# A change to a kernel

A Trainium2 kernel in raw Bass. Each change is traced through the code before it is run; then its result is given, and at the end why.

## The inputs

From the reference program:

~~~python
kernel_name = 'mk_flamingo_gated_d1_seqx_r8_6d6b5d'
~~~

The reference program's inputs, by name, type and shape:

~~~text
x: float32 [4, 256, 256]
ctx_1024: float32 [4, 256, 128]
g_xattn: float32 [1]
g_ffn: float32 [1]
L0_xattn_Wq: float32 [128, 128]
L0_xattn_bq: float32 [128]
L0_xattn_Wk: float32 [128, 128]
L0_xattn_bk: float32 [128]
L0_ffn_rw1: float32 [256, 128]
L0_ffn_rw2: float32 [128, 8]
L0_ffn_w1: float32 [8, 256, 1024]
L0_ffn_b1: float32 [8, 1024]
L0_ffn_w2: float32 [8, 1024, 256]
L0_ffn_b2: float32 [8, 256]
~~~

## The kernel

This version passes the check below. Parts that the changes do not touch are left out, as marked.

~~~python
import concourse.bass as bass
from concourse import mybir
from contextlib import ExitStack
P = 128
B, L, D = 4, 256, 256
C = 128
TOK = B * L
T = TOK // P
N_EXP, HID, TOPK = 8, 1024, 2
DC = D // P
HC = HID // P
RH = 128
# ... lines 13 to 20 left out
QPE = 4
QUARTERS = QPE * N_EXP
# ... lines 23 to 27 left out
C_ID, C_UP, C_IOTA = 0, P, 2 * P
# ... lines 29 to 32 left out
C_TOK = C_BLK + BLOCKS
# ... lines 34 to 36 left out
def flamingo_moe_kernel(nc, x, ctx_in, g_x, g_f, Wq, bq, Wk, bk, rw1, rw2, w1, b1, w2, b2, consts, out):
# ... lines 38 to 42 left out
    with ctx:
        def sb(name, shape, dt):
            return ctx.enter_context(nc.sbuf_tensor(name, shape, dt))
        def sem(name):
            return ctx.enter_context(nc.semaphore(name))
        x_table = nc.dram_tensor("x_table", [ROWS_X, 2 * D], F16, kind="Internal").ap()
        y_table = nc.dram_tensor("y_table", [ROWS_Y, D], F32, kind="Internal").ap()
        w_hi = sb("w_hi", [P, QUARTERS, QW], F16)
        w_lo = sb("w_lo", [P, QUARTERS, QW], BF16)
        filler = w_hi[:, QUARTERS - 1, 0:512]
# ... lines 53 to 56 left out
        FETCH_SLOT = QUARTERS % RING
        w1f = stage[:, FETCH_SLOT:FETCH_SLOT + 4, :].rearrange("p (u h) n -> p u h n", u=2)
        w1f_hi = [w1f[:, u, 0, :].bitcast(F16).rearrange("p (d n) -> p d n", d=DC) for u in range(2)]
        w1f_lo = [w1f[:, u, 1, :].bitcast(BF16).rearrange("p (d n) -> p d n", d=DC) for u in range(2)]
        y_in = stage[:, :, :].rearrange("p a (b n) -> p (a b) n", n=D)
        cst = sb("cst", [P, C_ALL], F32)
        xs = sb("xs", [P, T, D], F32)
        lnx = sb("lnx", [P, T, D], F32)
        cf = sb("cf", [P, T, C], F32)
        cfT = sb("cfT", [P, TOK], F32)
        qT = sb("qT", [P, TOK], F32)
        kT = sb("kT", [P, TOK], F32)
        prob = sb("prob", [P, 2, 2, L], F32)
        probT = sb("probT", [P, 2, 2, L], F32)
        lnT = sb("lnT", [P, 2, 2, L], F32)
# ... lines 72 to 78 stand in the diff
        wqkT = lnx_flat[:, 3 * D:3 * D + 2 * C].rearrange("p (a n) -> p a n", a=2)
        xT_of = [lnT[:, 0, :, :], lnT[:, 1, :, :]] + [
            lnx_flat[:, 2 * D * b:2 * D * b + 2 * D].rearrange("p (c n) -> p c n", c=2) for b in (2, 3)]
        diag = qT[:, :].rearrange("p (b j n) -> p b j n", b=B, j=2)
        cf_flat = cf[:, :, :].rearrange("p t n -> p (t n)")
        prob_of = [prob[:, 0, :, :], prob[:, 1, :, :]] + [
            cf_flat[:, 2 * L * u:2 * L * u + 2 * L].rearrange("p (j n) -> p j n", j=2) for u in range(2)]
        b1r_s = sb("b1r_s", [HC * N_EXP, P], F32)
        b1r = b1r_s[:, :]
        rw1_s = sb("rw1_s", [P, DC, RH], F32)
        rw2_s = sb("rw2_s", [P, N_EXP], F32)
        b1T = sb("b1T", [P, HC * N_EXP], F32)
# ... lines 91 to 114 left out
        wprod = qT[:, 4 * L - 4 * TE:4 * L - 2 * TE].rearrange("p (k t e) -> p k t e", k=TOPK, t=T)
        dcat = qT[:, 4 * L - 2 * TE:4 * L].rearrange("p (k t e) -> p k t e", k=TOPK, t=T)
# ... lines 117 to 119 left out
        E16 = sb("E16", [P, TOPK, T, N_EXP], F16)
# ... lines 121 to 132 left out
        Etok = sb("Etok", [P, TOPK, T, N_EXP], F16)
# ... lines 134 to 149 left out
        warm = sb("warm", [P, 3], F32)
        z = sb("z", [P, T], F32)
        wk = sb("wk", [P, TOPK, T], F32)
        act_f = sb("act_f", [P, TOPK, N_EXP], F32)
        cat = sb("cat", [P, T, CAT], F32)
        catT = kT[0:CAT, :]
        xg = probT[:, :, :, :].rearrange("p a b n -> p (a b n)").bitcast(F16).rearrange(
            "p (u n) -> p u n", u=4)
        xT = cfT[:, 0:2 * D].bitcast(F16).rearrange("p (u n) -> p u n", u=2)
        h_hi = cf[:, :, :].rearrange("p t n -> p (t n)").bitcast(F16).rearrange(
            "p (u c n) -> p u c n", u=2, c=HC)
        h_lo = lnT[:, :, :, :].rearrange("p a b n -> p (a b n)").bitcast(BF16).rearrange(
# ... lines 162 to 167 stand in the diff
        at = 3 * TE
        pick = scratch[:, at:at + TOPK * T].rearrange("p (k t) -> p k t", k=TOPK)
        slot, r_i = [scratch[:, at + n * TOPK * T:at + (n + 1) * TOPK * T].bitcast(I32) for n in (1, 2)]
        r_f = scratch[:, at + 3 * TOPK * T:at + 4 * TOPK * T]
        second = scratch[:, 4 * TE:5 * TE].rearrange("p (t e) -> p t e", t=T)
        sprod = scratch[:, 6 * TE:8 * TE].rearrange("p (k t e) -> p k t e", k=TOPK, t=T)
        rest = lnx_flat[:, 4 * D:4 * D + 8 * TE]
        ge = rest[:, 0:TE].rearrange("p (a b) -> p a b", a=N_EXP)
        ltc = rest[:, TE:TE + N_EXP * (N_EXP + 1)].rearrange("p (a b) -> p a b", a=N_EXP)
        slotb = rest[:, 3 * TE:4 * TE].rearrange("p (t e) -> p t e", t=T)
        rprod = rest[:, 4 * TE:6 * TE].rearrange("p (k t e) -> p k t e", k=TOPK, t=T)
        rslot, blk_i = [rest[:, 6 * TE + n * TOPK * T:6 * TE + (n + 1) * TOPK * T].bitcast(I32) for n in range(2)]
        ident = cst[:, C_ID:C_ID + P]
# ... lines 181 to 185 left out
        tokp1 = cst[:, C_TOK:C_TOK + TOPK * T].rearrange("p (k t) -> p k t", k=TOPK)
        dcode = cst[:, C_DUM:C_DUM + N_EXP]
        in_cst, in_ctx, in_wqk, in_bqk, in_gate = [
            sem(n) for n in ("in_cst", "in_ctx", "in_wqk", "in_bqk", "in_gate")]
        in_x = [sem("in_x0"), sem("in_x1")]
        in_router, in_bias = sem("in_router"), sem("in_bias")
        in_w = [sem(f"in_w{r}") for r in range(RING)]
        hi_ready, lo_pool, lo_dve = sem("hi_ready"), sem("lo_pool"), sem("lo_dve")
        v_step = sem("v_step")
        small_ready, zero_ready, zero_sent = sem("small_ready"), sem("zero_ready"), sem("zero_sent")
        var_ready, std_ready = sem("var_ready"), sem("std_ready")
        tg_ready = sem("tg_ready")
        tr_w, tr_ctx = sem("tr_w"), sem("tr_ctx")
        wT_ready, ctxT_a, ctxT_v = sem("wT_ready"), sem("ctxT_a"), sem("ctxT_v")
        q_done, k_done, q_ready, k_ready = sem("q_done"), sem("k_done"), sem("q_ready"), sem("k_ready")
        energy, max_ready, exp_ready, prob_ready = sem("energy"), sem("max_ready"), sem("exp_ready"), sem("prob_ready")
# ... lines 202 to 208 stand in the diff
            sem(n) for n in ("choice_ready", "counted", "onehot_ready", "rest_ready", "codes_done", "index_ready",
                             "eb_ready")]
        yidx_ready = sem("yidx_ready")
        elg_ready, hh_ready, hi_pool = sem("elg_ready"), sem("hh_ready"), sem("hi_pool")
        w1_fetched = [sem("w1_fetched0"), sem("w1_fetched1")]
        gcol_ready, ycol_ready = sem("gcol_ready"), sem("ycol_ready")
        gathered = [sem(f"gathered{s}") for s in range(4)]
        used_ready = sem("used_ready")
        scattered = [sem(f"scattered{s}") for s in range(4)]
        tr_x, xT_ready, h_done, gelu_done, h_ready, y_done, y_ready = [
            sem(n) for n in ("tr_x", "xT_ready", "h_done", "gelu_done", "h_ready", "y_done", "y_ready")]
# ... lines 220 to 227 stand in the diff
        def by_dve(q):
            return q in DVE_QUARTERS
        def low_done(q):
            mine = [k for k in range(q + 1) if by_dve(k) == by_dve(q)]
            return (lo_dve if by_dve(q) else lo_pool), len(mine)
        def wait_weights(engine, q):
            for dve in (False, True):
                mine = [k for k in range(q + 1) if by_dve(k) == dve]
                if mine:
                    engine.wait_ge(*low_done(mine[-1]))
        JN = BLOCKS // 2
        LEAST = (TOPK * TOK + N_EXP + P - 1) // P
# ... lines 240 to 261 left out
        def slot_free(engine, i, u):
            if not static(i):
                engine.wait_ge(scattered[u], 8 * (i - u) - 32)
            elif i >= 4:
# ... lines 266 to 272 left out
        def _(sp):
            sp.dma_start(cst[:, :], consts).then_inc(in_cst, 16)
            sp.dma_start(cf[:, :, :], ctx_in.rearrange("b (p j) c -> p b j c", p=P)).then_inc(in_ctx, 16)
            for h in range(2):
                sp.dma_start(xs[:, 4 * h:4 * h + 4, :],
                             x[2 * h:2 * h + 2, :, :].rearrange("b (p j) n -> p b j n", p=P)).then_inc(in_x[h], 16)
            sp.dma_start(b1r, b1.rearrange("e (c p) -> (e c) p", p=P)).then_inc(in_bias, 16)
            sp.dma_start(rw1_s[:, :, :], rw1.rearrange("(d p) n -> p d n", p=P)).then_inc(in_router, 16)
            sp.dma_start(rw2_s[:, :], rw2).then_inc(in_router, 16)
            for q in range(QUARTERS):
                if q >= RING:
                    sp.wait_ge(*high_done(q - RING))
                    sp.wait_ge(*low_done(q - RING))
                e, half = q // QPE, q % 2
                if q % QPE < 2:
                    src = w1[e, P * half:P * half + P, :]
                    dst = stage[:, q % RING, :]
                else:
                    src = w2[e, HID // 2 * half:HID // 2 * (half + 1), :].rearrange("(c p) n -> p c n", p=P)
                    dst = stage[:, q % RING, :].rearrange("p (c n) -> p c n", n=D)
                sp.dma_start(dst, src).then_inc(in_w[q % RING], 16)
            sp.wait_ge(zero_ready, 3)
            sp.dma_start(cb[N_EXP:2 * N_EXP, :], b2).then_inc(in_cb, 16)
            def fetch_w1(j, u):
                e = sp.value_load(eb[0:1, bass.ds(2 * j + u, 1)], min_val=0, max_val=N_EXP - 1)
                if not isinstance(j, int) or j > JS:
                    sp.wait_ge(h_done, 4 * j + 2 * u - 2)
                for h in range(2):
# ... lines 301 to 307 stand in the diff
            jl, odd = last_pair(sp), odd_blocks(sp)
            with sp.Fori(JS + 1, JN - 1) as j:
                with sp.If(j < jl):
                    for u in range(2):
                        fetch_w1(j, u)
            for u in range(2):
                fetch_w1(jl, u)
            for i in range(JS, NS):
                sp.wait_ge(*scattered_by(i, i % 2))
            sp.dma_start(cb[0:N_EXP, :], y_table[ZERO_TOKEN:ZERO_TOKEN + N_EXP, :]).then_inc(in_cb, 16)
            sp.wait_ge(scattered[0], 16 * jl - 16)
            sp.wait_ge(scattered[1], 16 * odd - 32)
            for q in range(T // 2):
                for k in range(TOPK):
                    r0 = 1 + k * SECOND + 2 * q * P
                    sp.dma_start(y_in[:, k * T + 2 * q:k * T + 2 * q + 2, :],
                                 y_table[r0:r0 + 2 * P, :].rearrange("(p t) n -> p t n", p=P)
                                 ).then_inc(in_y[k][q], 16)
            for q in range(T // 2):
                sp.wait_ge(out_ready, 2 * q + 2)
                sp.dma_start(out.rearrange("b (p j) n -> p b j n", p=P)[:, q, :, :],
                             y_in[:, 2 * q:2 * q + 2, :]).then_inc(out_sent, 16)
            sp.wait_ge(out_sent, 16 * (T // 2))
        @block.gpsimd
        def _(pool):
            wait = pool.wait_ge
            def lows(a, b):
                for q in range(a, b):
                    if by_dve(q):
                        continue
                    wait(*high_done(q))
                    for n in range(0, QW, PIECE):
                        last = nc.gpsimd.tensor_tensor(out=w_lo[:, q, n:n + PIECE], in0=stage[:, q % RING, n:n + PIECE],
                                                       in1=w_hi[:, q, n:n + PIECE], op=ALU.subtract)
                    last.then_inc(lo_pool, 1)
            def own(a, b):
                for q in range(a, b):
                    wait(in_w[q % RING], 16 * (q // RING + 1))
                    nc.gpsimd.tensor_copy(w_hi[:, q, :], stage[:, q % RING, :]).then_inc(hi_pool, 1)
                    lows(q, q + 1)
# ... lines 348 to 366 left out
            def refill(i, u, freed, landed):
                wait(tr_x, freed + 1)
                wait(gathered[xg_slot(i, u)], landed)
                gather(i, u)
            def put(i, u):
                slot_free(pool, i, u)
                if static(i):
                    rows = yidx[:, i:i + 1]
                else:
                    nc.gpsimd.tensor_copy(ycol[:, u:u + 1], yidx[:, bass.ds(i, 1)]).then_inc(ycol_ready, 1)
                    wait(ycol_ready, i - NS + 1)
                    rows = ycol[:, u:u + 1]
                wait(y_ready, i + 1)
                hold(i if static(i) else NS + u)
                nc.gpsimd.indirect_dma_start(
# ... lines 382 to 422 stand in the diff
                    refill(2 * j + 2 + u, u, 2 * j + u, 16 * (j - 1))
                    put(2 * j - 2 + u, u)
            pool.wait_ge(used_ready, 1)
            jl, used = last_pair(pool), used_blocks(pool)
            pair(JS)
            with pool.Fori(JS + 1, JN - 1) as j:
                with pool.If(j < jl):
                    pair(j)
            for u in range(2):
                put(2 * jl - 2 + u, u)
            put(2 * jl, 0)
            with pool.If(2 * jl + 1 < used):
                put(2 * jl + 1, 1)
        @block.scalar
        def _(act):
# ... lines 438 to 443 left out
            def high(a, b):
                for q in range(a, b):
                    act.wait_ge(in_w[q % RING], 16 * (q // RING + 1))
                    nc.scalar.activation(w_hi[:, q, :], stage[:, q % RING, :], ACT.Copy).then_inc(hi_ready, 1)
# ... lines 448 to 454 left out
            def project(h):
                act.wait_ge(q_done, h + 1)
                nc.scalar.activation(qT[:, 512 * h:512 * h + 512], bank[3 + h][:, :], ACT.Identity,
# ... lines 458 to 462 left out
            def exps(b):
                act.wait_ge(max_ready, b + 1)
                for j in range(2):
                    nc.scalar.activation(prob_of[b][:, j, :], bank[e_bank[b]][:, L * j:L * j + L], ACT.Exp, bias=nmax[:, 2 * b + j:2 * b + j + 1],
# ... lines 467 to 471 left out
                nc.scalar.activation(probT[:, b % 2, :, :], bank[e_bank[b]][:, :].rearrange("p (c n) -> p c n", c=2),
                                     ACT.Copy).then_inc(probT_ready, 1)
            def lnT_copy(b):
                act.wait_ge(tr_ln, b + 1)
                nc.scalar.activation(xT_of[b], bank[3 + b][:, :].rearrange("p (c n) -> p c n", c=2),
                                     ACT.Copy).then_inc(lnT_a, 1)
            def xnT_copy(b):
                act.wait_ge(tr_xn, b + 1)
                if b >= 2:
                    act.wait_ge(rh_done, b - 1)
                nc.scalar.activation(xnT[:, b % 2, :, :], bank[e_bank[b]][:, :].rearrange("p (c n) -> p c n", c=2),
# ... lines 483 to 491 stand in the diff
                    act.wait_ge(mixed, b + 1)
                nc.scalar.activation(split[b][:, :, 0:D], lnx[:, 2 * b:2 * b + 2, :], ACT.Copy).then_inc(high_ready, 1)
            def send(b):
                act.wait_ge(split_ready, b + 1)
                act.dma_start(x_table[1 + L * b:1 + L * b + L, :].rearrange("(p j) n -> p j n", p=P),
                              split[b][:, :, :]).then_inc(table_sent[b % 2], 16)
            def deviation(n, out, var):
                act.wait_ge(var_ready, n)
                nc.scalar.activation(out, var, ACT.Sqrt, bias=eps[:, :]).then_inc(std_ready, 1)
            def second_deviation(b):
                deviation(b + 3, rstd2[:, 2 * b:2 * b + 2], mv2[:, 2 * b:2 * b + 2, 1])
            act.wait_ge(in_bqk, 32)
            project(0)
            deviation(1, rstd[:, 0:4], mv[:, 0:4, 1])
            nc.scalar.activation(warm[:, 1:2], eps[:, :], ACT.Exp)
            act.wait_ge(in_gate, 32)
            nc.scalar.activation(tg[:, :], gate[:, :], ACT.Tanh).then_inc(tg_ready, 1)
            exps(0)
            project(1)
            exps(1)
            probT_copy(0)
            exps(2)
            exps(3)
            probT_copy(1)
            deviation(2, rstd[:, 4:T], mv[:, 4:T, 1])
# ... lines 517 to 552 stand in the diff
                    cc = 4 * half + c
                    bias = b1T[:, e * HC + cc:e * HC + cc + 1] if isinstance(e, int) else b1T[:, bass.ds(e * HC + cc, 1)]
                    h = bank[(0 if u == 0 else 6) + half][:, c * P:c * P + P]
                    last = nc.scalar.activation(h, h, ACT.Gelu, bias=bias)
                last.then_inc(gelu_done, 1)
            def hidden_high(i, u, half):
                act.wait_ge(gelu_done, 2 * i + half + 1)
                if half == 0 and i > 1:
                    act.wait_ge(y_done, i - 1)
                nc.scalar.activation(h_hi[:, u, 4 * half:4 * half + 4, :],
                                     bank[(0 if u == 0 else 6) + half][:, :].rearrange("p (c n) -> p c n", n=P),
                                     ACT.Copy).then_inc(hh_ready, 1)
            for i in range(NS):
# ... lines 566 to 572 stand in the diff
            def gelus(i, u):
                e = act.value_load(eb[0:1, bass.ds(i, 1)], min_val=0, max_val=N_EXP - 1)
                for half in range(2):
                    gelu_half(i, u, e, half)
            with act.Fori(JS, JN - 1) as j:
                with act.If(j < jl):
                    for u in range(2):
                        gelus(2 * j + u, u)
            gelus(2 * jl, 0)
            with act.If(2 * jl + 1 < used):
                gelus(2 * jl + 1, 1)
        @block.vector
        def _(dve):
            steps = [0]
            def step(ins):
                steps[0] += 1
                ins.then_inc(v_step, 1)
                dve.wait_ge(v_step, steps[0])
            def low(q):
                dve.wait_ge(*high_done(q))
                nc.vector.tensor_tensor(out=w_lo[:, q, :], in0=stage[:, q % RING, :], in1=w_hi[:, q, :],
                                        op=ALU.subtract).then_inc(lo_dve, 1)
            nc.vector.memset(eps[:, :], EPS)
            nc.vector.memset(zrow, 0.0).then_inc(zero_ready, 1)
            nc.vector.memset(filler, 1.0).then_inc(zero_ready, 1)
# ... lines 598 to 601 left out
            dve.wait_ge(tr_w, 1)
            nc.vector.tensor_copy(wqkT[:, :, :], bank[0][:, 0:2 * C].rearrange("p (a n) -> p a n", a=2)).then_inc(wT_ready, 1)
# ... lines 604 to 606 left out
            nc.vector.tensor_copy(ident16[:, :], ident)
            nc.vector.tensor_copy(identb[:, :], ident)
# ... lines 609 to 619 left out
            def shares(b):
                dve.wait_ge(exp_ready, 2 * b + 2)
                step(nc.vector.reciprocal(rinv[:, 2 * b:2 * b + 2], rsum[:, 2 * b:2 * b + 2]))
                for j in range(2):
                    last = nc.vector.tensor_scalar(diag[:, b, j, :], ident, rinv[:, 2 * b + j:2 * b + j + 1],
# ... lines 625 to 646 left out
            def residual(b):
                dve.wait_ge(mixed, b + 1)
                for t in (2 * b, 2 * b + 1):
                    nc.vector.scalar_tensor_tensor(out=xs[:, t, :], in0=bank[3 + b][:, L * (t % 2):L * (t % 2) + L],
# ... lines 651 to 684 left out
            first_pull(0)
            shares(3)
            residual(0)
            second_stats(0)
            first_pull(1)
            second_norm(0)
            residual(1)
            second_stats(1)
            second_norm(1)
            residual(2)
            second_stats(2)
            residual(3)
# ... lines 697 to 704 stand in the diff
                return ap.unsqueeze(2).broadcast_to(te)
            dve.wait_ge(logits, B)
            lg = bank[1][:, 0:T * N_EXP].rearrange("p (t e) -> p t e", t=T)
            for k in range(TOPK):
                src, below = (lg, dlg) if k == 0 else (lg2, dlg2)
                step(nc.vector.tensor_reduce(out=top[:, k, :], in_=src, axis=X, op=ALU.max))
                step(nc.vector.tensor_tensor(out=below, in0=src, in1=t_bc(top[:, k, :]), op=ALU.subtract))
                step(nc.vector.scalar_tensor_tensor(out=sc, in0=below, scalar=0.0, in1=e_bc(desc),
                                                    op0=ALU.is_equal, op1=ALU.mult))
                step(nc.vector.tensor_reduce(out=pick[:, k, :], in_=sc, axis=X, op=ALU.max))
                step(nc.vector.tensor_tensor(out=E16[:, 0, :, :] if k == 0 else second, in0=e_bc(desc),
                                             in1=t_bc(pick[:, k, :]), op=ALU.is_equal))
                if k == 0:
                    step(nc.vector.scalar_tensor_tensor(out=lg2, in0=E16[:, 0, :, :], scalar=-BIG,
                                                        in1=lg, op0=ALU.mult, op1=ALU.add))
            nc.vector.tensor_tensor(out=M16[:, T - 1:2 * T - 1, :], in0=E16[:, 0, :, :], in1=second,
                                    op=ALU.add).then_inc(choice_ready, 1)
            kte = [P, TOPK, T * N_EXP]
# ... lines 723 to 729 stand in the diff
            rank2 = rank.unsqueeze(1).broadcast_to(kte)
            step(nc.vector.tensor_tensor(out=sprod.rearrange("p k t e -> p k (t e)"), in0=e2, in1=rank2, op=ALU.mult))
            with nc.allow_low_precision(reason="whole numbers below 2 ** 12, one of them above 0"):
                step(nc.vector.tensor_reduce(out=slot, in_=sprod.rearrange("p k t e -> p (k t) e"),
                                             axis=X, op=ALU.add))
            step(nc.vector.tensor_scalar(r_i, slot, P - 1, None, ALU.bitwise_and))
            step(nc.vector.tensor_copy(r_f, r_i))
            nc.vector.scalar_tensor_tensor(out=oh_first.rearrange("p k t e -> p k (t e)"), in0=rank2, scalar=float(P),
                                           in1=Etok[:, :, :, :].rearrange("p k t e -> p k (t e)"),
                                           op0=ALU.is_lt, op1=ALU.mult)
            FOUR = 4
            kf = [P, FOUR, P]
# ... lines 742 to 766 left out
            def rest_of_blocks():
# ... lines 768 to 786 left out
                nc.vector.tensor_tensor(out=oh_rest, in0=oh_rest,
                                        in1=tokp1.rearrange("p k t -> p (k t)").unsqueeze(2).broadcast_to(kb),
# ... lines 789 to 812 left out
            def hidden_of(u, half):
                return bank[(0 if u == 0 else 6) + half][:, :].rearrange("p (c n) -> p c n", n=P)
            def hidden_low(i, u, half):
                cs = slice(4 * half, 4 * half + 4)
                dve.wait_ge(hh_ready, 2 * i + half + 1)
                nc.vector.tensor_tensor(out=h_lo[:, u, cs, :], in0=hidden_of(u, half), in1=h_hi[:, u, cs, :],
                                        op=ALU.subtract).then_inc(h_ready, 1)
            def hidden_split(i, u, half):
                if half == 0:
                    dve.wait_ge(y_done, i - 1)
                dve.wait_ge(gelu_done, 2 * i + half + 1)
                nc.vector.tensor_copy(h_hi[:, u, 4 * half:4 * half + 4, :], hidden_of(u, half)).then_inc(hh_ready, 1)
                hidden_low(i, u, half)
            def y_copy(i, u):
                dve.wait_ge(y_done, i + 1)
                slot_free(dve, i, u)
                nc.vector.tensor_copy(ysb[:, y_slot(i, u), :], bank[4 + u][:, 0:D]).then_inc(y_ready, 1)
# ... lines 830 to 852 left out
            def constant_weights(k):
                if k == 0:
                    step(nc.vector.tensor_scalar(act_f[:, :, :], tot[:, :, :], 0.0, None, ALU.is_gt))
                step(nc.vector.tensor_tensor(out=dcat[:, k, :, :], in0=e_bc(act_f[:, k, :]), in1=E16[:, k, :, :],
                                             op=ALU.subtract))
                step(nc.vector.tensor_tensor(out=dcat[:, k, :, :], in0=dcat[:, k, :, :], in1=t_bc(wk[:, k, :]),
                                             op=ALU.mult))
                step(nc.vector.tensor_tensor(out=wprod[:, k, :, :], in0=e_bc(act_f[:, k, :]), in1=t_bc(wk[:, k, :]),
                                             op=ALU.mult))
            def constant_sum():
                nc.vector.tensor_tensor(out=cat[:, :, 0:N_EXP], in0=dcat[:, 0, :, :], in1=dcat[:, 1, :, :], op=ALU.add)
# ... lines 864 to 890 stand in the diff
            def pair(j):
                i = 2 * j
                xT_copy(i + 1, 1)
                if isinstance(j, int) and j == JS:
                    hidden_low(i - 1, 1, 1)
                else:
                    hidden_split(i - 1, 1, 1)
                hidden_split(i, 0, 0)
                y_copy(i - 1, 1)
                xT_copy(i + 2, 0)
                hidden_split(i, 0, 1)
# ... lines 902 to 926 left out
            for half in range(2):
                nc.vector.tensor_copy(catT[:, 512 * half:512 * half + 512],
                                      bank[half][0:CAT, :]).then_inc(catT_ready, 1)
# ... lines 930 to 943 left out
        def _(pe):
            mm, tr = nc.tensor.matmul, nc.tensor.transpose
            e_bank = [1, 2, 0, 7]
            def keep_busy(n, b, data):
                for _ in range(n):
                    mm(bank[b][:, :], data[:, 0:P], data, start=True, stop=True)
            pe.wait_ge(zero_ready, 2)
            keep_busy(11, 0, filler)
            pe.wait_ge(in_cst, 16)
            pe.wait_ge(in_wqk, 32)
            for a in range(2):
                last = tr(bank[0][:, C * a:C * a + C], wqk[:, a, :], ident)
            last.then_inc(tr_w, 1)
            pe.wait_ge(in_ctx, 16)
            for h in range(2):
                for t in range(4):
                    last = tr(bank[1 + h][:, P * t:P * t + P], cf[:, 4 * h + t, :], ident)
                last.then_inc(tr_ctx, 1)
            def project(h):
                if h == 0:
                    pe.wait_ge(wT_ready, 1)
# ... lines 965 to 967 left out
                mm(bank[3 + h][:, :], wqkT[:, 0, :], cfT[:, 512 * h:512 * h + 512], start=True, stop=True).then_inc(q_done, 1)
                mm(bank[5 + h][:, :], wqkT[:, 1, :], cfT[:, 512 * h:512 * h + 512], start=True, stop=True).then_inc(k_done, 1)
            def energies(b):
                pe.wait_ge(q_ready, b // 2 + 1)
                pe.wait_ge(k_ready, b // 2 + 1)
                for j in range(2):
                    last = mm(bank[e_bank[b]][:, L * j:L * j + L], qT[:, L * b + P * j:L * b + P * j + P],
                              kT[:, L * b:L * b + L], start=True, stop=True)
                last.then_inc(energy, 1)
            def lnT_tr(b):
# ... lines 978 to 980 left out
                elif b == 2:
                    pe.wait_ge(k_ready, 1)
                elif b == 3:
                    pe.wait_ge(k_ready, 2)
                o = bank[7 if b < 2 else 3 + b]
                for c in range(2):
                    for j in range(2):
                        last = tr(o[:, L * c + P * j:L * c + P * j + P], xs[:, 2 * b + j, P * c:P * c + P], ident)
                last.then_inc(tr_ln, 1)
            def probT_tr(b):
                pe.wait_ge(prob_ready, b + 1)
                for c in range(2):
                    for j in range(2):
                        last = mm(bank[e_bank[b]][:, L * c + P * j:L * c + P * j + P],
                                  prob_of[b][:, j, P * c:P * c + P], diag[:, b, j, :], start=True, stop=True)
                last.then_inc(tr_p, 1)
            def mix(b):
# ... lines 998 to 1000 left out
                    pe.wait_ge(lnT_a, b - 1)
                pe.wait_ge(probT_ready, b + 1)
                for j in range(2):
                    for c in range(2):
                        last = mm(bank[3 + b][:, L * j:L * j + L], xT_of[b][:, c, P * j:P * j + P],
                                  probT[:, b % 2, c, :], start=(c == 0), stop=(c == 1))
                last.then_inc(mixed, 1)
            def xnT_tr(b):
                pe.wait_ge(xn_ready, 2 * b + 2)
                for c in range(2):
                    for j in range(2):
# ... lines 1012 to 1018 stand in the diff
                for c in range(DC):
                    last = mm(bank[3 + b][:, 0:L], rw1_s[:, c, :], xnT[:, b % 2, c, :], start=(c == 0), stop=(c == DC - 1))
                last.then_inc(rh_done, 1)
            def router_logits(b):
# ... lines 1023 to 1029 stand in the diff
            lnT_tr(0)
            energies(0)
            energies(1)
            project(1)
            lnT_tr(1)
            energies(2)
            probT_tr(0)
            pe.wait_ge(lnT_v, 2)
            energies(3)
            probT_tr(1)
            mix(0)
            lnT_tr(2)
            probT_tr(2)
            mix(1)
            lnT_tr(3)
            probT_tr(3)
            mix(2)
            xnT_tr(0)
            mix(3)
            router_hidden(0)
# ... lines 1050 to 1061 stand in the diff
            pe.wait_ge(small_ready, 1)
            keep_busy(6, 0, filler)
            pe.wait_ge(choice_ready, 1)
            n = T * N_EXP
            m2 = M16[:, :, :].rearrange("p t e -> p (t e)")
            mm(bank[4][:, 0:n], upper16[:, :], m2[:, (T - 1) * N_EXP:(2 * T - 1) * N_EXP], start=True, stop=False)
            for s in range(1, T):
                mm(bank[4][:, 0:n], ones16[:, :], m2[:, (T - 1 - s) * N_EXP:(2 * T - 1 - s) * N_EXP],
                   start=False, stop=(s == T - 1))
            mm(bank[4][:, P:P + n], ones16[:, :], m2[:, (T - 1) * N_EXP:(2 * T - 1) * N_EXP],
               start=True, stop=True).then_inc(counted, 1)
            pe.wait_ge(choice_ready, 2)
            mm(bank[5][:, 0:P], ones16[:, :], E16[:, :, :, :].rearrange("p k t e -> p (k t e)"), start=True, stop=True)
            keep_busy(4, 0, filler)
            pe.wait_ge(onehot_ready, 1)
            mm(bank[0][:, 0:N_EXP], col0[:, :], dumb[:, :], start=True, stop=False)
# ... lines 1078 to 1089 stand in the diff
                    last = mm(bank[4][:, D:D + REST], ohr[:, kt, :], oh_rest[:, kt, :], start=(kt == 0),
                              stop=(kt == TOPK * T - 1))
                last.then_inc(codes_done, 1)
            def tokens_tr(i, u):
                s = xg_slot(i, u)
                pe.wait_ge(*tokens_in(i, u))
                for c in range(2 * DC):
                    if c < DC:
                        last = tr(bank[2 + u][:, :].bitcast(F16)[:, P * c:P * c + P], xg[:, s, P * c:P * c + P], ident16[:, :])
                    else:
                        last = tr(bank[2 + u][:, :].bitcast(BF16)[:, P * c:P * c + P],
                                  xg[:, s, P * c:P * c + P].bitcast(BF16), identb[:, :])
# ... lines 1102 to 1106 left out
            def up(i, u, e, c):
# ... lines 1108 to 1115 left out
                for d in range(DC):
# ... lines 1117 to 1120 left out
                    mm(o, wh, xh[:, d, :], start=(d == 0), stop=False)
                    mm(o, wh, xl[:, d, :], start=False, stop=False)
                    last = mm(o, wl, xh[:, d, :], start=False, stop=(d == DC - 1))
                if c % 4 == 3:
                    last.then_inc(h_done, 1)
            def down(i, u, e, c):
                if c % 4 == 0:
                    pe.wait_ge(h_ready, 2 * i + c // 4 + 1)
                o = bank[4 + u][:, 0:D]
                ex = e if isinstance(e, int) else bass.ds(e, 1)
                mm(o, h_hi[:, u, c, :], w2_hi[:, ex, 1, c, :], start=(c == 0), stop=False)
                mm(o, h_hi[:, u, c, :], w2_lo[:, ex, 1, c, :], start=False, stop=False)
                last = mm(o, h_lo[:, u, c, :], w2_hi[:, ex, 1, c, :], start=False, stop=(c == HC - 1))
                if c == HC - 1:
                    last.then_inc(y_done, 1)
            tokens_tr(0, 0)
            for i in range(NS):
# ... lines 1138 to 1145 stand in the diff
                    up(i, u, i, c)
                    if i:
                        if c == 0:
                            wait_weights(pe, QPE * i - 1)
                        down(i - 1, 1 - u, i - 1, c)
                    elif c == 3:
                        pe.wait_ge(elg_ready, 1)
                        tokens_tr(1, 1)
            def first_half(j):
                ea, eb_ = [pe.snap(r, min_val=0, max_val=N_EXP - 1) for r in experts]
                tokens_tr(2 * j + 1, 1)
                for c in range(HC):
                    up(2 * j, 0, None, c)
                    down(2 * j - 1, 1, ea, c)
                return eb_
            def pair(j):
                i = 2 * j
                eb_ = first_half(j)
                load_experts(j + 1)
                tokens_tr(i + 2, 0)
                for c in range(HC):
                    up(i + 1, 1, None, c)
                    down(i, 0, eb_, c)
            wait_weights(pe, QUARTERS - 1)
# ... lines 1170 to 1178 left out
            def residual_to(q):
                mm(bank[(2, 3, 6, 7)[q]][:, :], ident, xs[:, 2 * q:2 * q + 2, :].rearrange("p t n -> p (t n)"),
                   start=True, stop=False)
            with pe.If(2 * jl + 1 < used):
                for c in range(HC):
# ... lines 1184 to 1187 left out
                for c in range(HC):
                    down(2 * jl + 1, 1, el, c)
            with pe.Else():
                residual_to(0)
                for c in range(HC):
# ... lines 1193 to 1196 left out
            for t in range(T):
                last = tr(bank[t // 4][0:CAT, P * (t % 4):P * (t % 4) + P], cat[:, t, :], ident)
# ... lines 1199 to 1203 left out
            for t in range(T):
                last = mm(bank[(2, 3, 6, 7)[t // 2]][:, (t % 2) * D:(t % 2 + 1) * D], catT[:, P * t:P * t + P],
# ... lines 1206 to 1210 left out
def shape_constants():
# ... lines 1212 to 1226 left out
    token = 1 + L * (t // 2)[None, :] + 2 * p[:, None] + (t % 2)[None, :]
# ... lines 1228 to 1231 left out
def kernel(**inputs):
# ... lines 1233 to 1245 left out
    args.append(nc.dram_tensor("out_0", (B, L, D), _mybir.dt.float32, kind="ExternalOutput").ap())
# ... lines 1247 to 1249 left out
~~~

## The check

Each version is built for the chip and then run in the instruction-level simulator with its race detector on. The run must end, and the outputs must be finite and agree with the reference within bounds. A version can fail by a data race, a semaphore race, a deadlock, NaN or inf, wrong values, a read of memory that it has not written, or a refusal by the build. The simulator fills memory that was never written with NaN and refuses most reads of bytes that still belong to an earlier tile.

## Change 1, to the kernel above

~~~diff
--- before.py
+++ after.py
@@ -72,7 +72,7 @@
         split = [v[:, :].bitcast(F16).rearrange("p (u j n) -> p u j n", u=2, j=2)[:, u]
                  for v in (cfT, probT[:, :, :, :].rearrange("p a b n -> p (a b n)")) for u in range(2)]
         xnT = kT[:, :].rearrange("p (u c n) -> p u c n", u=2, c=2)
-        rh = qT[:, 0:2 * L].rearrange("p (u n) -> p u n", u=2)
+        rh = qT[:, 0:3 * L].rearrange("p (u n) -> p u n", u=3)
         lnx_flat = lnx[:, :, :].rearrange("p t n -> p (t n)")
         zrow = lnx_flat[0:N_EXP, 0:D].bitcast(F16)
         wqk = lnx_flat[:, 2 * D:2 * D + 2 * C].rearrange("p (a n) -> p a n", a=2)
@@ -162,6 +162,7 @@
             "p (u c n) -> p u c n", u=2, c=HC)
         ysb = lnx_flat[:, 0:4 * D].rearrange("p (u n) -> p u n", u=4)
         bank = [ctx.enter_context(nc.psum_tensor(f"bank{i}", [P, 512], F32)) for i in range(8)]
+        tokens_p = bank[1][:, L:L + T]
         dlg = bank[3][:, 0:TE].rearrange("p (t e) -> p t e", t=T)
         scratch = bank[6]
         lg2, sc, dlg2 = [scratch[:, TE * n:TE * n + TE].rearrange("p (t e) -> p t e", t=T) for n in range(3)]
@@ -202,7 +203,7 @@
         tr_ln, tr_p, probT_ready = sem("tr_ln"), sem("tr_p"), sem("probT_ready")
         lnT_v, lnT_a = sem("lnT_v"), sem("lnT_a")
         mixed, x2_ready, xn_ready = sem("mixed"), sem("x2_ready"), sem("xn_ready")
-        tr_xn, xnT_ready, rh_done, rh_ready, logits = sem("tr_xn"), sem("xnT_ready"), sem("rh_done"), sem("rh_ready"), sem("logits")
+        tr_xn, xnT_ready, xnT_v, rh_done, rh_ready, logits = sem("tr_xn"), sem("xnT_ready"), sem("xnT_v"), sem("rh_done"), sem("rh_ready"), sem("logits")
         high_ready, split_ready = sem("high_ready"), sem("split_ready")
         table_sent = [sem("table_sent0"), sem("table_sent1")]
         choice_ready, counted, onehot_ready, rest_ready, codes_done, index_ready, eb_ready = [
@@ -220,8 +221,8 @@
         tr_cat, catT_ready, cat_ready, in_cb, const_done, out_ready, out_sent = [
             sem(n) for n in ("tr_cat", "catT_ready", "cat_ready", "in_cb", "const_done", "out_ready", "out_sent")]
         in_y = [[sem(f"in_y{k}_{q}") for q in range(T // 2)] for k in range(TOPK)]
-        DVE_QUARTERS = (8, 9, 10, 12, 13, 15, 16, 18, 19, 21, 22, 24, 25, 27, 28, 30, 31)
-        POOL_HIGHS = (0, 1, 2)
+        DVE_QUARTERS = (6, 7, 8, 13, 14, 15, 17, 19, 20, 23, 24, 26, 28, 29, 30, 31)
+        POOL_HIGHS = (0, 1, 2, 3, 4, 5, 9)
         def high_done(q):
             mine = [k for k in range(q + 1) if (k in POOL_HIGHS) == (q in POOL_HIGHS)]
             return (hi_pool if q in POOL_HIGHS else hi_ready), len(mine)
@@ -301,7 +302,7 @@
                     sp.dma_start(w1f[:, u, h, :].bitcast(I32).unsqueeze(1),
                                  w1_words[h][:, bass.ds(e, 1), 0:QW]).then_inc(w1_fetched[u], 16)
             sp.wait_ge(eb_ready, 1)
-            wait_weights(sp, QUARTERS - 1)
+            wait_weights(sp, QUARTERS - 3)
             fetch_w1(JS, 0)
             fetch_w1(JS, 1)
             sp.wait_ge(used_ready, 1)
@@ -382,41 +383,38 @@
                     out=y_table, out_offset=bass.IndirectOffsetOnAxis(ap=rows, axis=0),
                     in_=ysb[:, y_slot(i, u), :], in_offset=None, bounds_check=ROWS_Y - 1,
                     oob_is_err=False).then_inc(scattered[y_slot(i, u)], 16)
-            own(0, 3)
-            lows(3, 4)
+            own(0, 6)
             token_low(0)
-            lows(4, 5)
+            own(9, 10)
             token_low(1)
-            lows(5, 6)
             token_low(2)
             token_low(3)
-            lows(6, 8)
+            lows(10, 13)
             wait(index_ready, 1)
             wait(zero_sent, 32)
             for u in range(2):
                 wait(table_sent[u], 32)
             for i in range(4):
                 gather(i, i % 2)
-            lows(11, 12)
             refill(4, 0, 0, 16)
             refill(5, 1, 1, 16)
-            lows(14, 15)
+            lows(16, 17)
+            refill(6, 0, 2, 16)
+            lows(18, 19)
             wait(yidx_ready, 1)
             put(0, 0)
-            refill(6, 0, 2, 16)
-            lows(17, 18)
+            refill(7, 1, 3, 16)
+            lows(21, 22)
             put(1, 1)
-            refill(7, 1, 3, 16)
-            lows(20, 21)
+            lows(22, 23)
             put(2, 0)
+            lows(25, 26)
+            put(3, 1)
+            lows(27, 28)
             wait(index_ready, 2)
             refill(NS, 0, 4, 32)
-            lows(23, 24)
-            put(3, 1)
+            put(4, 0)
             refill(NS + 1, 1, 5, 32)
-            lows(26, 27)
-            put(4, 0)
-            lows(29, 30)
             put(5, 1)
             def pair(j):
                 for u in range(2):
@@ -483,9 +481,9 @@
                                      ACT.Copy).then_inc(xnT_ready, 1)
             def router_gelu(b):
                 act.wait_ge(rh_done, b + 1)
-                if b >= 2:
-                    act.wait_ge(logits, b - 1)
-                nc.scalar.activation(rh[:, b % 2, :], bank[3 + b][:, 0:L], ACT.Gelu).then_inc(rh_ready, 1)
+                if b == 3:
+                    act.wait_ge(logits, 1)
+                nc.scalar.activation(rh[:, b % 3, :], bank[3 + b][:, 0:L], ACT.Gelu).then_inc(rh_ready, 1)
             def token_high(b):
                 act.wait_ge(xn_ready, 2 * b + 2)
                 if b >= 2:
@@ -517,36 +515,36 @@
             lnT_copy(2)
             probT_copy(2)
             second_deviation(0)
-            high(3, 4)
+            high(6, 7)
             lnT_copy(3)
             probT_copy(3)
             second_deviation(1)
-            high(4, 5)
+            high(7, 8)
             xnT_copy(0)
             token_high(0)
             second_deviation(2)
-            high(5, 6)
+            high(8, 9)
             xnT_copy(1)
             second_deviation(3)
             router_gelu(0)
+            router_gelu(1)
             token_high(1)
-            router_gelu(1)
-            xnT_copy(2)
+            xnT_copy(3)
             router_gelu(2)
-            xnT_copy(3)
             token_high(2)
             router_gelu(3)
             token_high(3)
             send(0)
-            high(6, 8)
+            high(10, 11)
             send(1)
-            high(8, 9)
             send(2)
+            high(11, 12)
             send(3)
+            high(12, 13)
             act.wait_ge(choice_ready, 1)
             nc.scalar.activation(elg[:, :, :], dlg, ACT.Exp).then_inc(elg_ready, 1)
             nc.scalar.activation(warm[:, 2:3], tg[:, 0:1], ACT.Gelu)
-            high(9, 17)
+            high(13, 18)
             def gelu_half(i, u, e, half):
                 act.wait_ge(h_done, 2 * i + half + 1)
                 for c in range(4):
@@ -566,7 +564,7 @@
                 for half in range(2):
                     gelu_half(i, i % 2, i, half)
                     hidden_high(i, i % 2, half)
-                    q = 17 + 2 * i + half
+                    q = 18 + 2 * i + half
                     high(q, min(q + 1, QUARTERS))
             act.wait_ge(used_ready, 1)
             jl, used = last_pair(act), used_blocks(act)
@@ -697,8 +695,12 @@
             second_stats(3)
             second_norm(2)
             second_norm(3)
-            dve.wait_ge(tr_w, 2)
-            nc.vector.tensor_copy(b1T[:, :], bank[7][:, 0:HC * N_EXP]).then_inc(wT_ready, 1)
+            dve.wait_ge(tr_xn, 3)
+            dve.wait_ge(rh_done, 1)
+            nc.vector.tensor_copy(xnT[:, 0, :, :], bank[0][:, :].rearrange("p (c n) -> p c n", c=2)).then_inc(xnT_v, 1)
+            low(6)
+            low(7)
+            low(8)
             def e_bc(ap):
                 return ap.unsqueeze(1).broadcast_to(te)
             def t_bc(ap):
@@ -723,7 +725,7 @@
             e2 = E16[:, :, :, :].rearrange("p k t e -> p k (t e)")
             nc.vector.tensor_copy(E16[:, 1, :, :], second).then_inc(choice_ready, 1)
             nc.vector.tensor_tensor(out=Etok[:, 1, :, :], in0=second, in1=t_bc(tokp1[:, 1, :]), op=ALU.mult)
-            step(nc.vector.tensor_tensor(out=Etok[:, 0, :, :], in0=E16[:, 0, :, :], in1=t_bc(tokp1[:, 0, :]),
+            step(nc.vector.tensor_tensor(out=Etok[:, 0, :, :], in0=E16[:, 0, :, :], in1=t_bc(tokens_p),
                                          op=ALU.mult))
             dve.wait_ge(counted, 1)
             rank = bank[4][:, 0:T * N_EXP]
@@ -864,27 +866,29 @@
                 nc.vector.tensor_copy(cat[:, :, 2 * N_EXP:CAT], shift[:, :].unsqueeze(2))
                 nc.vector.tensor_tensor(out=cat[:, :, N_EXP:2 * N_EXP], in0=wprod[:, 0, :, :], in1=wprod[:, 1, :, :],
                                         op=ALU.add).then_inc(cat_ready, 1)
-            low(8)
-            low(9)
+            low(13)
+            low(14)
             scatter_rows(0, N_EXP)
             counts_of_choices()
+            dve.wait_ge(tr_w, 2)
+            nc.vector.tensor_copy(b1T[:, :], bank[7][:, 0:HC * N_EXP])
             xT_copy(0, 0)
-            low(10)
+            low(15)
             xT_copy(1, 1)
             hidden_low(0, 0, 0)
-            between = {0: (12, 13), 1: (15,), 2: (16, 18), 3: (19, 21), 4: (22, 24), 5: (25, 27, 28), 6: (30, 31)}
+            between = {0: (17,), 1: (19, 20), 2: (), 3: (23, 24), 4: (26,), 5: (28, 29), 6: (30, 31)}
             for i in range(NS - 1):
                 u = i % 2
                 xT_copy(i + 2, u)
                 hidden_low(i, u, 1)
                 for q in between[i]:
                     low(q)
-                if i == 1:
+                if i == 2:
                     rest_of_blocks()
-                elif i == 3:
+                elif i == 4:
                     rest_of_indices()
-                elif i == 4:
                     experts_of_blocks()
+                elif i == 5:
                     used_counts()
                 hidden_low(i + 1, 1 - u, 0)
                 y_copy(i, u)
@@ -1012,7 +1016,10 @@
                         last = tr(bank[e_bank[b]][:, L * c + P * j:L * c + P * j + P], lnx[:, 2 * b + j, P * c:P * c + P], ident)
                 last.then_inc(tr_xn, 1)
             def router_hidden(b):
-                pe.wait_ge(xnT_ready, b + 1)
+                if b == 2:
+                    pe.wait_ge(xnT_v, 1)
+                else:
+                    pe.wait_ge(xnT_ready, min(b + 1, 3))
                 pe.wait_ge(x2_ready, 2 * b + 2)
                 if b == 0:
                     pe.wait_ge(in_router, 32)
@@ -1023,7 +1030,7 @@
                 pe.wait_ge(rh_ready, b + 1)
                 for j in range(2):
                     t = 2 * b + j
-                    last = mm(bank[1][:, t * N_EXP:(t + 1) * N_EXP], rh[:, b % 2, P * j:P * j + P], rw2_s[:, :],
+                    last = mm(bank[1][:, t * N_EXP:(t + 1) * N_EXP], rh[:, b % 3, P * j:P * j + P], rw2_s[:, :],
                               start=True, stop=True)
                 last.then_inc(logits, 1)
             project(0)
@@ -1050,12 +1057,13 @@
             xnT_tr(1)
             router_hidden(1)
             xnT_tr(2)
+            xnT_tr(3)
+            router_logits(0)
             router_hidden(2)
-            router_logits(0)
             router_logits(1)
-            xnT_tr(3)
+            router_hidden(3)
             router_logits(2)
-            router_hidden(3)
+            mm(tokens_p, ident, tokp1[:, 0, :], start=True, stop=True)
             pe.wait_ge(in_bias, 16)
             tr(bank[7][:, 0:HC * N_EXP], b1r, cst[0:HC * N_EXP, C_ID:C_ID + HC * N_EXP]).then_inc(tr_w, 1)
             router_logits(3)
@@ -1078,12 +1086,11 @@
             for kt in range(TOPK * T):
                 if kt % 4 == 0:
                     pe.wait_ge(onehot_ready, kt // 4 + 1)
-                    pe.wait_ge(wT_ready, 2)
-                    keep_busy(1, 7, filler)
+                    keep_busy(1, 1, filler)
                 last = mm(bank[0][:, 0:N_EXP], ohr[:, kt, :], oh_first[:, kt // T, kt % T, :], start=False,
                           stop=(kt == TOPK * T - 1))
             last.then_inc(codes_done, 1)
-            keep_busy(9, 7, filler)
+            keep_busy(9, 1, filler)
             def rest_of_codes():
                 pe.wait_ge(rest_ready, 1)
                 for kt in range(TOPK * T):
@@ -1138,8 +1145,8 @@
                 u = i % 2
                 if i:
                     tokens_tr(i + 1, 1 - u)
-                if i == 4:
-                    pe.wait_ge(y_ready, i - 1)
+                if i == 5:
+                    pe.wait_ge(y_ready, 3)
                     rest_of_codes()
                 wait_weights(pe, QPE * i + 1)
                 for c in range(HC):
~~~

### Trace

1. Hunks in order.
- `rh` grows from two slots to three, `qT[:, 0:768]`.
- `tokens_p = bank[1][:, 256:264]` is new.
- Semaphore `xnT_v` is new.
- `DVE_QUARTERS` and `POOL_HIGHS` change.
- SP waits for `QUARTERS - 3` before `fetch_w1`.
- The pool order of `own`, `lows`, `refill` and `put` changes.
- `router_gelu` uses `b % 3`. The ACT order and `high` ranges change, and the loop base becomes 18.
- DVE copies `xnT` slot 0 from bank 0 and does lows 6 to 8 early. The `b1T` copy moves later and loses its increment.
- `Etok` reads `tokens_p`.
- `between` changes. `rest_of_blocks` moves to i=2, `rest_of_indices` to i=4 and `used_counts` to i=5.
- `router_hidden` and `router_logits` are reordered, and a matmul into `tokens_p` is added.
- `keep_busy` targets bank 1. `rest_of_codes` moves to i=5.

2. Is every quarter converted once?
- Highs: pool does 0-5 and 9. ACT does 6, 7, 8, 10, 11, 12, 13-17, then 18+2i+half, which reaches 31; at i=7 the ranges are empty.
- Pool lows: 0-5, 9, 10-12, 16, 18, 21, 22, 25, 27.
- DVE lows: 6-8, 13, 14, 15, 17, 19, 20, 23, 24, 26, 28-31.
- The sets are complementary and ascending, so the counts in `high_done` and `low_done` hold.

3. Three router slots: slot 2 is `qT[:, 512:768]`, the bytes of `diag[:, 2]`. Its last printed reader is `probT_tr(2)`, which PE runs before `router_hidden(2)`, and ACT writes the slot after `rh_done` 3. Slot 0 is rewritten by b=3 after `act.wait_ge(logits, 1)`. `wprod` starts at column 768. Views at lines 91 to 114 are left out.

4. `xnT` block 2: DVE waits `tr_xn` 3 and `rh_done` 1, so bank 0 is written and slot 0 has been read. PE waits `xnT_v` 1. Block 3 is ACT's third `xnT_ready` increment, matching `min(4, 3)`. Its slot 1 is protected by `rh_done` 2, which `router_hidden(1)` gives.

5. Can the router order hang? PE runs `xnT_tr(3)`, then `router_logits(0)` on `rh_ready` 1. ACT gives that after `rh_done` 1. ACT's `xnT_copy(3)` needs `tr_xn` 4 and `rh_done` 2, both given before `router_hidden(2)`. `router_gelu(3)` needs `logits` 1 and `rh_done` 4. No cycle appears.

6. `tokens_p`: the matmul has fp32 operands in SBUF and an fp32 output of eight columns, which is legal. It clears bits of bank 1 but not data, as the Trainium skill on PSUM states, so the finished logits stay. It precedes `router_logits(3)`, whose `logits` 4 the DVE awaits. The `Etok` instruction is a `step`, finished before `onehot_ready`, and PE awaits that before `keep_busy(1, 1, filler)`. The read is safe.

7. Bank 7 and `b1T`: `xnT_copy(3)` has read bank 7 before `router_hidden(3)`, hence before the bias transpose. The new copy waits `tr_w` 2 and precedes `xT_copy(0, 0)` on the strict-FIFO DVE. ACT's first bias read follows `h_done`, which needs that `xT`. The first `up` write to bank 7 is for block 1. The printed waits close it.

8. Ring and hang check. `RING` is left out. Slots `FETCH_SLOT` to +3 hold quarters 32-RING to 35-RING, all at most 29 if RING is 6 or more; its value cannot be confirmed. With six slots, `high(12)` needs DVE `low(6)`, issued before the router choice. `high(18)` needs low 12, `high(24)` needs pool low 18, `high(28)` pool low 22 and `high(31)` pool low 25. Pool low 22 waits for `put(1)`, hence `y_done` 2 from PE at i=2, whose own weight waits stop at quarter 9. PE at i=7 needs DVE 28 and 29, done at DVE i=5. No cycle.

9. Now `rest_of_codes`. At PE i=5, `pe.wait_ge(y_ready, 3)` shows that `y_copy(2)` has read bank 4, last written by `down(2, 0)`. The codes go to `bank[4][:, D:D+REST]`, signalled by `codes_done`. No cycle: PE reaches this point without DVE's i=4 tail, and the DVE wait can then end.

10. Who reads those columns, and what does PE do next? The codes feed the second `index_ready`, so the DVE consumer is `rest_of_indices`, whose body is left out. In the old order it ran at DVE i=3, before `hidden_low(4, 0, 0)`. PE's `down(4, 0)` begins with `pe.wait_ge(h_ready, 9)`, given by that very `hidden_low`. The reads were therefore ordered before the writes of bank 4.

11. In the new order DVE i=3 runs `hidden_low(4, 0, 0)`, giving `h_ready` 9. DVE i=4 runs `xT_copy(6, 0)`, then `hidden_low(4, 0, 1)` with `h_ready` 10, `low(26)`, and only then `rest_of_indices`. PE at i=5 runs `rest_of_codes`, `wait_weights` 21, `up(5, 1, 5, 0)`, `wait_weights` 19 and `down(4, 0, 4, 0)` into `bank[4][:, 0:D]`. Its `h_ready` 9 is already met, and `c == 4` needs only 10.

12. Might another wait order them? Block 5's `xT` was copied at DVE i=3. Weights up to 21 need DVE lows 19 and 20 from i=1. Neither lies after `rest_of_indices`. In the printed lines nothing orders the DVE read of bank 4 with PE's writes of the same bank. The columns differ, but the Trainium skill on PSUM says that two engines on one bank and quadrant collide even at disjoint columns. The retained `y_ready` wait protects against exactly this kind of pair.

13. Remaining places: `used_counts` at i=5 precedes ACT's and SP's use through `used_ready`. The pool's `index_ready` 2 wait comes after `put(3)`, so `y_copy(4)` and `y_copy(5)` find their slots. PE's `tokens_tr(8, 0)` at i=7 follows `refill(NS, ...)`, reachable once the DVE finishes i=4.

14. Weighing: progress, the counts, the router slots and `tokens_p` close. The one printed ordering that is lost is `h_ready` 9 standing behind `rest_of_indices`. The reader's body is unseen, and a brief read may finish during `up(5)`, so some doubt remains. The forecast is a PSUM bank conflict on bank 4 between `rest_of_indices` and `down(4, 0)`.

Verdict before the run: it fails with a data race (chance of passing: 38 in 100).

### Result

The version failed with a data race.

~~~text
PsumBankConflict: PSUM bank conflict (core 0): DVE READ(bank4) and the earlier PE WRITE(bank4) both use PSUM bank 4, partitions 0-31, and nothing orders them: the earlier instruction is PE instruction #579 and engine DVE is only synchronized with PE instructions through #545.
Prior Instruction I-2718 :  PE Matmult out=[dt.float32@bank4_set:[[512, 128], [1, 256]]] in=[dt.float16@w_hi_set+19200:[[32768, 128], [1, 256]], dt.float16@cf_set+384:[[2048, 128], [1, 128]]] start_tensor_calc=False stop_tensor_calc=False tile_size=(128, 128) tile_position=(0, 0) 
Current Instruction I-1665 : DVE TensorCopy wait:S[codes_done]>=2 out=[dt.float32@code_set+8:[[24, 128], [1, 16]]] in=[dt.float32@bank4_set+256:[[512, 128], [1, 16]]]  update:S[v_step]++1
~~~

## Trying a fix

Steps 11 and 12 found it: PE instruction #579, a `down(4, 0)` matmul, writes bank 4 while the DVE TensorCopy of `rest_of_indices`, holding only `codes_done` 2 (PE #545), reads it. The read must precede `hidden_low(4, 0, 0)`, the source of `h_ready` 9; DVE i=3 supplies that.

~~~diff
--- before.py
+++ after.py
@@ -886,6 +886,7 @@
                 if i == 2:
                     rest_of_blocks()
+                elif i == 3:
+                    rest_of_indices()
                 elif i == 4:
-                    rest_of_indices()
                     experts_of_blocks()
                 elif i == 5:
~~~

At DVE i=3 the bank 4 read ends before `h_ready` 9, which `down(4, 0)` awaits. The new risk is a hang: DVE waits for `codes_done` 2, and PE must finish i=4. That needs `h_ready` 8, `y_ready` 3, `rest_ready` 1 and weights through 17, all supplied earlier. No cycle shows in printed lines. The remaining doubt is a second fault in left-out bodies or in the later `used_counts`. Chance of passing: 83 in 100.

The patched version passed the check.

The run confirms that the race is gone and that codes at PE i=5 form no hang; the patched version was not run on a chip. The patch cures the fault but takes back one moved call: `hidden_low(4, 0, 0)` now waits for the codes. The waits for `y_ready` 3 and `rest_ready` 1 belong to PE i=5, before the codes, and not to finishing i=4. "The read must precede `hidden_low(4, 0, 0)`" is too strong, since a new semaphore could order the pair. The body of `rest_of_indices` is left out, but the two versions differ only in the place of its call, so the run supports naming it as the reader.

## Why change 1 failed

The rule comes from the message and from the Trainium skill's page on PSUM: two engines that use one bank and quadrant need an order between them, even where their columns differ. Before the change, `rest_of_indices()` stood at DVE i=3 ahead of the `hidden_low` that releases the next writer, so the wait on `h_ready` ordered the pair. A chip would be harmed if the accesses overlap: error 1004 and wrong reads.

The trace in hindsight. The forecast was right. Steps 10 to 12 decided it, and they hold. Step 10 rested on the unprinted body of `rest_of_indices`; the message settles that the DVE reads bank 4 after the codes. Step 14's doubt that a brief read might finish during `up(5)` does not matter, since nothing orders the pair. Steps 3 and 8 rested on left-out lines; the patched version keeps those places and passes.

To carry over. When a PSUM read is moved later on one engine, find the increment that followed it and released the next writer of that bank, and check that the read still precedes that increment or that another wait orders the pair, even if the columns differ.
